# A change to a kernel

A Trainium2 kernel in raw Bass for eight cores. Each change is traced through the code before it is run; then its result is given, and at the end why.

## The inputs

From the reference program:

~~~python
kernel_name = 'mk_hybrid_d1_jaxref_r8_d0d799'
~~~

The reference program's inputs, by name, type and shape, before any split over the cores:

~~~text
L0_attn_a_x: float32 [4, 512, 256]
L0_attn_a_Wq_sem: float32 [128, 256]
L0_attn_a_Wk_sem: float32 [128, 256]
L0_attn_a_Wq_geo: float32 [128, 256]
L0_attn_a_Wk_geo: float32 [128, 256]
L0_attn_a_Wv: float32 [256, 256]
L0_attn_a_Wo: float32 [256, 256]
L0_attn_b_Wqg: float32 [256, 3072]
L0_attn_b_Wkv: float32 [256, 3072]
L0_attn_b_Wo: float32 [2048, 256]
L0_attn_b_ls_iaw: float32 [16]
L0_attn_b_ls_hws: float32 [16]
L0_ffn_w1: float32 [704, 256]
L0_ffn_w2: float32 [704, 256]
L0_ffn_w3: float32 [256, 704]
~~~

## The kernel

This version passes the check below. Parts that the changes do not touch are left out, as marked.

~~~python
from contextlib import ExitStack
import concourse.bass as bass
from concourse import mybir
F32 = mybir.dt.float32
F32R = mybir.dt.float32r
BF16 = mybir.dt.bfloat16
ALU = mybir.AluOpType
ACT = mybir.ActivationFunctionType
AX = mybir.AxisListType
P = 128
B, S, DM = 4, 512, 256
NCORES = 8
HALVES = NCORES // B
OWN = S // HALVES
TB, TO = S // P, OWN // P
KD = DM // P
H = 16
DH = 16
NG, GH = 4, 4
HALF = DH // 2
MROWS = 2
KROWS = 3 * DH
MASKED = -1e30
DK, DV = 64, 128
NPAIR = H // 2
PW = 2 * (DK + 2 * DV)
KC, VC, GC = 0, 2 * DK, 2 * DK + 2 * DV
QW = 2 * 2 * DK
FF = 704
NF = -(-FF // P)
# ... lines 31 to 38 stand in the diff
            return ctx.enter_context(nc.sbuf_tensor(name, shape, dt))
        def sem(name):
            return ctx.enter_context(nc.semaphore(name))
        xres = sb("xres", [P, TB, DM])
        xT_hi = sb("xT_hi", [P, KD, S], F32R)
        xT_lo = sb("xT_lo", [P, KD, S], F32R)
        big_hi = sb("big_hi", [P, 1536], F32R)
        big_lo = sb("big_lo", [P, 1536], F32R)
        wv_hi = sb("wv_hi", [P, KD, DM], F32R)
        wv_lo = sb("wv_lo", [P, KD, DM], F32R)
        woa_hi = sb("woa_hi", [P, KD, DM], F32R)
# ... lines 50 to 60 stand in the diff
        rstd = sb("rstd", [P, TB])
        expo = sb("expo", [P, 16])
        eps = sb("eps", [P, TB])
        xn = sb("xn", [P, TB, DM])
        ls_sb = sb("ls_sb", [P, 2, H])
        head = sb("head", [P, 4, H])
        own_sb = sb("own_sb", [P, 2])
        own_ident = sb("own_ident", [P, HALVES, P])
        asum = sb("asum", [P, 3])
        total = sb("total", [P, 3])
        thr = sb("thr", [P, 3, 3])
        mx = sb("mx", [P, GH * TB])
        m2 = sb("m2", [P, MROWS * GH * TB], F32R)
        mT = sb("mT", [MROWS * GH * TB, P])
# ... lines 75 to 79 left out
        w12_raw = ffn_raw[:, 0:2 * KD * FP].rearrange("p (w k f) -> p w k f", w=2, k=KD)
        w3_raw = ffn_raw[:, 2 * KD * FP:].rearrange("p (f c) -> p f c", f=NF)
        raw = (w12_raw[:, 0], w12_raw[:, 1], w3_raw)
        quantized = (w12q[:, 0], w12q[:, 1], w3q[:, :, :])
        U = sa("U", [P, 2 * GH * 1280])
# ... lines 85 to 92 stand in the diff
        qs = sa("qs", [P, NG, GH, S], F32R)
        ks = sa("ks", [P, NG, GH, S], F32R)
        region.close()
        w_raw = [sb(f"w_raw{i}", [P, KD * PW + 2 * DM]) for i in range(2)]
# ... lines 97 to 133 left out
        ninv = sb("ninv", [P, 2, TO])
        norm = sb("norm", [P, 4, 2, TO])
# ... lines 136 to 154 stand in the diff
            "p2_mm", "p2_exp", "pv_mm", "ot_copied", "ot_tr", "den_inv", "att_set", "at_tr", "at_hi", "at_lo", "oa_mm", "x_a"))
        (up_mm, sig_set, hid_set, hi_set, lo_set, dn_mm, dn_half, x_f) = (sem(n) for n in (
            "up_mm", "sig_set", "hid_set", "hi_set", "lo_set", "dn_mm", "dn_half", "x_f"))
        (ls_exp, r_set, ident_set, own_tr, own_hi, own_lo, res_pick, res_set) = (sem(n) for n in (
            "ls_exp", "r_set", "ident_set", "own_tr", "own_hi", "own_lo", "res_pick", "res_set"))
        (w_hi_set, w_lo_set, qw_in, qw_hi_set, qw_lo_set) = (sem(n) for n in (
            "w_hi_set", "w_lo_set", "qw_in", "qw_hi_set", "qw_lo_set"))
        (k_mm, q_mm, kv_mm, g_mm, kss_mm, qt_mm, sim_mm, agg_mm, ss_mm, o_mm) = (sem(n) for n in (
            "k_mm", "q_mm", "kv_mm", "g_mm", "kss_mm", "qt_mm", "sim_mm", "agg_mm", "ss_mm", "o_mm"))
        (ksq_set, k_hi_set, k_lo_set, qsq_set, v_copied, vsq_set, silu_set, gate_set) = (sem(n) for n in (
            "ksq_set", "k_hi_set", "k_lo_set", "qsq_set", "v_copied", "vsq_set", "silu_set", "gate_set"))
        (qred_set, qmax_set, qpow_set, qr_set, qn_set, qt_hi, qt_lo, q_zero) = (sem(n) for n in (
            "qred_set", "qmax_set", "qpow_set", "qr_set", "qn_set", "qt_hi", "qt_lo", "q_zero"))
        (kmax_set, vred_set, vmax_set, kpow_set, vpow_set, bias_set, scale_set) = (sem(n) for n in (
            "kmax_set", "vred_set", "vmax_set", "kpow_set", "vpow_set", "bias_set", "scale_set"))
        (relu_set, attn_set, agg2_set, gated_set, g_hi_set, g_lo_set) = (sem(n) for n in (
            "relu_set", "attn_set", "agg2_set", "gated_set", "g_hi_set", "g_lo_set"))
        (nsq_set, npow_set, norm_set, weight_set, tanh_set, factor_set, x_b) = (sem(n) for n in (
            "nsq_set", "npow_set", "norm_set", "weight_set", "tanh_set", "factor_set", "x_b"))
        block = ctx.enter_context(nc.Block())
        P1_BANKS = [(0, (3,)), (1, (0, 2)), (6, (1,))]
# ... lines 176 to 182 stand in the diff
        def out_bank(n):
            return ZB if n < H - 1 else XB
        AGG_BANKS = [7, 5]
        KSS_BANK, KSS_AT = 5, OWN
        NSS_BANK, NSS_AT = 7, OWN
# ... lines 188 to 191 left out
        FFN_TOK = (S, OWN)
        def ln_rows(u):
            return xres if u < 3 else res
        def ln_out(u):
            return (xT_hi, xT_lo) if u < 3 else (xo_hi, xo_lo)
        def ln_half(u, h):
            n = LN_TILES[u] // 2
# ... lines 199 to 242 stand in the diff
                    sp.wait_ge(w_hi_set, 2 * (p - 1))
                    sp.wait_ge(w_lo_set, 4 * (p - 1))
                sp.dma_start(w_raw[p % 2][:, :], wb[p]).then_inc(wb_in[p % 2], 16)
                if p % 2 == 0:
                    if p:
                        sp.wait_ge(qw_hi_set, p // 2)
                        sp.wait_ge(qw_lo_set, p // 2)
                    sp.dma_start(qw_raw[:, :], wq[p // 2]).then_inc(qw_in, 16)
            for t in range(TO):
                sp.wait_ge(x_f, 2 + t + 1)
                sp.dma_start(out[t * P:(t + 1) * P, :], res[:, t, :]).then_inc(y_out, 16)
            sp.wait_ge(y_out, TO * 16)
        @block.gpsimd
        def _(pool):
# ... lines 257 to 262 stand in the diff
                    tiles, _, done = ln_half(u, h)
                    at = slice(tiles.start, tiles.stop)
                    pool.wait_ge(ln_mv, done)
                    pool.tensor_tensor(varied[:, at], mv[:, at, 1], eps[:, at], ALU.add).then_inc(ln_eps, 1)
# ... lines 267 to 290 stand in the diff
            def low_weights(p, first, n):
                for c in range(first, first + n):
                    if c == first or c == 3:
                        pool.wait_ge(w_hi_set, 2 * p + (2 if c == 3 else 1))
                    if c < 3:
                        at = slice(c * 512, min((c + 1) * 512, KD * PW))
                        pool.tensor_tensor(w_lo[p % 2][:, at], w_raw[p % 2][:, at], w_hi[p % 2][:, at].bitcast(F32),
                                           ALU.subtract).then_inc(w_lo_set, 1)
                    else:
                        pool.tensor_tensor(wo_lo[:, p % 3].rearrange("p h c -> p (h c)"), w_raw[p % 2][:, KD * PW:],
                                           wo_hi[:, p % 3].rearrange("p h c -> p (h c)").bitcast(F32), ALU.subtract).then_inc(w_lo_set, 1)
# ... lines 302 to 362 left out
                    query_norms(p + 2)
            ln_rstd_of(3)
# ... lines 365 to 375 stand in the diff
                    n = tokens.stop - tokens.start
                    act.wait_ge(ln_tp, 2 * u + h + 1)
# ... lines 378 to 419 stand in the diff
            def ot_out(k):
                act.wait_ge(pv_mm, k + 1)
                if k >= 2:
                    act.wait_ge(ot_tr, k - 1)
                act.activation(OTs[:, k % 2], bank[OT_BANK], ACT.Copy).then_inc(ot_copied, 1)
            def attended_high(c):
# ... lines 426 to 441 stand in the diff
            act.activation(head[:, 3, :], ls_sb[:, 1, :], ACT.Exp).then_inc(ls_exp, 1)
            act.preload_act_table(ACT.Sigmoid)
# ... lines 444 to 558 left out
        def _(dve):
# ... lines 560 to 566 left out
            def ln_norm(u):
                for h in range(2):
# ... lines 569 to 572 left out
                    for t in tiles:
                        dve.tensor_scalar(xn[:, t, :], ln_rows(u)[:, t, :], mv[:, t, 0:1], rstd[:, t:t + 1],
                                          ALU.subtract, ALU.mult).then_inc(ln_xn, 1)
            def ln_low(u):
                hi, lo = ln_out(u)
                for h in range(2):
                    tokens = ln_half(u, h)[1]
                    n = tokens.stop - tokens.start
# ... lines 581 to 626 stand in the diff
                dve.wait_ge(p1_red, 12 * (k + 1))
                if k >= 1:
                    dve.wait_ge(m_tr, k)
                dve.tensor_scalar(m2[:, 0:n], mx[:, :], -1.0, None, ALU.mult).then_inc(m_split, 1)
                dve.wait_ge(m_split, 2 * k + 1)
                dve.scalar_tensor_tensor(m2[:, n:2 * n], mx[:, :], -1.0, m2[:, 0:n].bitcast(F32), ALU.mult, ALU.subtract).then_inc(m_split, 1)
            def normalise(k):
                ot = bank[TR_BANK].rearrange("p (t g c) -> p t g c", t=TB, g=GH)
                dve.wait_ge(ot_tr, k + 1)
                if k >= 1:
                    dve.wait_ge(att_set, k)
                dve.reciprocal(rden[:, :, :], ot[:, :, :, DH:DH + 1].rearrange("p t g o -> p t (g o)")).then_inc(den_inv, 1)
                dve.wait_ge(den_inv, k + 1)
                dve.tensor_tensor(att[:, :, k * GH * DH:(k + 1) * GH * DH].rearrange("p t (g d) -> p t g d", g=GH), ot[:, :, :, 0:DH],
                                  rden[:, :, :].rearrange("p t (g o) -> p t g o", o=1).broadcast_to([P, TB, GH, DH]),
                                  ALU.mult).then_inc(att_set, 1)
# ... lines 643 to 663 stand in the diff
                rows = xres[:, 2 * r:2 * r + 2, :]
                dve.tensor_tensor(rows, bank[OUT_BANKS[r]].rearrange("p (t c) -> p t c", t=2), rows, ALU.add).then_inc(x_a, 1)
# ... lines 666 to 670 left out
            dve.tensor_scalar(head[:, 0, :], head[:, 0, :], 1.0, None, ALU.add).then_inc(r_set, 1)
# ... lines 672 to 871 left out
        def _(pe):
            def ln_transpose(u):
                for h in range(2):
                    tiles, _, done = ln_half(u, h)
                    pe.wait_ge(ln_xn, done)
                    for k in range(KD):
                        for i, t in enumerate(tiles):
                            c = (k * len(tiles) + i) * P
                            last = pe.transpose(bank[LN_BANKS[u][h]][:, c:c + P], xn[:, t, k * P:(k + 1) * P], ident)
                    last.then_inc(ln_tp, 1)
            def split_product(to, left, right):
                for i, (a, b) in enumerate(((0, 0), (0, 1), (1, 0))):
# ... lines 884 to 969 stand in the diff
                    pe.wait_ge(at_lo, k // 2)
                for t in range(TB):
                    last = pe.transpose(bank[TR_BANK][:, t * P:(t + 1) * P], OTs[:, k % 2, t * P:(t + 1) * P], ident)
                last.then_inc(ot_tr, 1)
            def transpose_attended(c):
                pe.wait_ge(att_set, 2 * c + 2)
# ... lines 976 to 996 stand in the diff
                    for i, (x_t, w) in enumerate(((xT_hi, woa_hi), (xT_hi, woa_lo), (xT_lo, woa_hi))):
                        last = pe.matmul(bank[OUT_BANKS[r]][:, (t % 2) * DM:(t % 2 + 1) * DM], x_t[:, c, t * P:(t + 1) * P], w[:, c, :],
                                         start=(c == 0 and t % 2 == 0 and i == 0), stop=(c == KD - 1 and i == 2), skip_group_check=True)
                if c == KD - 1:
                    last.then_inc(oa_mm, 1)
            transpose_values(NG - 1)
# ... lines 1003 to 1007 left out
            def ffn_pe(v):
# ... lines 1009 to 1020 left out
                def down(f):
                    n = NF * v + f
                    pe.wait_ge(lo_set, n + 1)
                    for h in range(2):
                        tiles = ln_half(2 * v + 1, h)[0]
                        for j, t in enumerate(tiles):
                            for i, part in enumerate((big_hi, big_lo)):
                                last = pe.matmul(bank[DOWN_BANKS[h]][:, j * DM:(j + 1) * DM],
                                                 part[:, (f % 3) * S + t * P:(f % 3) * S + (t + 1) * P], w3q[:, f, :],
                                                 start=(f == 0 and j == 0 and i == 0), stop=(f == NF - 1 and i == 1),
                                                 skip_group_check=True)
# ... lines 1032 to 1100 left out
            def key_squares(p):
# ... lines 1102 to 1104 left out
                for j in range(TB):
                    at = KSS_AT + 2 * j
# ... lines 1107 to 1117 left out
            def similarities(p, hh, i):
# ... lines 1119 to 1128 left out
                for j in (2 * i, 2 * i + 1):
                    to = bank[SIM_BANKS[i]][:, (j % 2) * OWN:(j % 2 + 1) * OWN]
# ... lines 1131 to 1146 left out
            def output_squares(p):
                pe.wait_ge(agg2_set, 2 * p + 2)
                pe.wait_ge(gated_set, 2 * p + 1)
                for hh in range(2):
                    for t in range(TO):
                        at = NSS_AT + TO * hh + t
                        last = pe.matmul(bank[NSS_BANK][:, at:at + 1], agg2[hh][:, t * P:(t + 1) * P], ones[:, 0:1], start=True, stop=True)
                last.then_inc(ss_mm, 1)
            def project_out(p, hh):
                n = 2 * p + hh
                to = bank[out_bank(n)]
# ... lines 1158 to 1207 left out
def laid_out(inputs):
# ... lines 1209 to 1211 left out
    heads = GH * group + member
    plain, swapped = heads * HALF + d, heads * HALF + (d + HALF // 2) % HALF
    wqk = np.concatenate([a["L0_attn_a_Wq_sem"].T[:, plain], a["L0_attn_a_Wq_geo"].T[:, plain], a["L0_attn_a_Wq_geo"].T[:, swapped],
# ... lines 1215 to 1220 left out
    consts = np.concatenate([np.eye(P), np.where(i[None, :] > i[:, None], MASKED, 0.0), np.ones((P, P)),
# ... lines 1222 to 1229 left out
    w12 = np.zeros((2, DM, FP), np.float32)
    w12[:, :, :FF] = a["L0_ffn_w1"].T, a["L0_ffn_w2"].T
    w3 = np.zeros((FP, DM), np.float32)
# ... lines 1233 to 1250 left out
~~~

## The check

Each version is built for the chip and then run in the instruction-level simulator with its race detector on. The run must end, and the outputs must be finite and agree with the reference within bounds. A version can fail by a data race, a semaphore race, a deadlock, NaN or inf, wrong values, a read of memory that it has not written, or a refusal by the build. The simulator fills memory that was never written with NaN and refuses most reads of bytes that still belong to an earlier tile.

## Change 1, to the kernel above

~~~diff
--- before.py
+++ after.py
@@ -31,8 +31,6 @@
 FP = NF * P
 LN_EPS, Q_EPS, NORM_EPS = 1e-5, 1e-8, 1e-12
 def program(nc, x, consts, own, wqk, wv, wo_a, w12, w3, wb, wq, ls, out):
-    scratch = nc.dram_tensor("qk_parts", (2, NG, 2 * DH, GH * S), F32, kind="Internal").ap()
-    mscratch = nc.dram_tensor("max_parts", (NG, MROWS * GH * TB, P), F32, kind="Internal").ap()
     ctx = ExitStack()
     with ctx:
         def sb(name, shape, dt=F32):
@@ -50,11 +48,14 @@
         woa_lo = sb("woa_lo", [P, KD, DM], F32R)
         w12q = sb("w12q", [P, 2, KD, FP], F32R)
         w3q = sb("w3q", [P, NF, DM], F32R)
-        cst = sb("cst", [P, 3, P])
-        ident, mask32, ones = (cst[:, i, :] for i in range(3))
+        ident = sb("ident", [P, P])[:, :]
+        ones = sb("ones", [P, P])[:, :]
+        maskrow = sb("maskrow", [P, S])
         headsum = sb("headsum", [P, 2])
         ident_b = sb("ident_b", [P, P], BF16)
         mask_b = sb("mask_b", [P, P], BF16)
+        masked = sb("masked", [P, 2, 1280])
+        zero = sb("zero", [P, 1])
         stats = sb("stats", [P, TB, 6])
         mv = sb("mv", [P, TB, 2])
         varied = sb("varied", [P, TB])
@@ -85,8 +86,8 @@
         PT = U[:, :].rearrange("p (b g c) -> p b g c", b=2, g=GH)
         wqk_raw, wv_raw, woa_raw = U[:, 0:1536], U[:, 1536:2048], U[:, 2048:2560]
         trig = U[:, 2560:3584].rearrange("p (i t) -> p i t", i=2)
-        rot = U[:, 3584:5632].rearrange("p (s y t) -> p s y t", s=2, y=2)
-        parts = U[:, 5632:9728].rearrange("p (s a y t) -> p s a y t", s=2, a=2, y=2)
+        rot = U[:, 3584:5632].rearrange("p (q y t) -> p q y t", q=2, y=2)
+        parts = U[:, 5632:9728].rearrange("p (q a y t) -> p q a y t", q=2, a=2, y=2)
         vg = sa("vg", [P, TB, H, 2 * DH])
         OTs = sa("OTs", [P, 2, S])
         att = sa("att", [P, TB, DM])
@@ -136,19 +137,21 @@
         psum = ctx.enter_context(nc.psum_tensor("psum", [P, 8 * 512], F32))
         bank = [psum[:, i * 512:(i + 1) * 512] for i in range(8)]
         x_in = [sem(f"x_in{h}") for h in range(2)]
-        (const_in, wqk_in, trig_in, wv_in, ffn_in, woa_in, ls_in, y_out) = (sem(n) for n in (
-            "const_in", "wqk_in", "trig_in", "wv_in", "ffn_in", "woa_in", "ls_in", "y_out"))
-        (half_set, bf_const, wa_hi, wa_lo) = (sem(n) for n in ("half_set", "bf_const", "wa_hi", "wa_lo"))
+        (ident_in, mask_in, ones_in, trig_in, wv_in, woa_in, ls_in, y_out) = (sem(n) for n in (
+            "ident_in", "mask_in", "ones_in", "trig_in", "wv_in", "woa_in", "ls_in", "y_out"))
+        wqk_in = [sem(f"wqk_in{k}") for k in range(KD)]
+        ffn_in = [sem(f"ffn_in{w}") for w in range(3)]
+        (half_set, warm_set, mask_zero, bf_const, qs_zero, wq_hi, wq_lo0, wq_lo1, wa_hi, wa_lo) = (sem(n) for n in (
+            "half_set", "warm_set", "mask_zero", "bf_const", "qs_zero", "wq_hi", "wq_lo0", "wq_lo1", "wa_hi", "wa_lo"))
         (as_done, as_tot, tot_out, thr_set, below_set, wq_set) = (sem(n) for n in (
             "as_done", "as_tot", "tot_out", "thr_set", "below_set", "wq_set"))
         (ln_stats, ln_mv, ln_eps, ln_rstd, ln_xn, ln_tp, ln_hi, ln_lo) = (sem(n) for n in (
             "ln_stats", "ln_mv", "ln_eps", "ln_rstd", "ln_xn", "ln_tp", "ln_hi", "ln_lo"))
-        (pj_mm, pj_t, pj_rot, pj_hi, pj_lo, v_mm, v_out, vg_pad, ks_ones, qs_zero) = (sem(n) for n in (
-            "pj_mm", "pj_t", "pj_rot", "pj_hi", "pj_lo", "v_mm", "v_out", "vg_pad", "ks_ones", "qs_zero"))
-        pj_out = [sem(f"pj_out{g}") for g in range(NG)]
+        (pj_mm, pj_t, pj_rot, pj_hi, pj_lo, v_mm, v_out, vg_pad, ks_ones) = (sem(n) for n in (
+            "pj_mm", "pj_t", "pj_rot", "pj_hi", "pj_lo", "v_mm", "v_out", "vg_pad", "ks_ones"))
         stack_in = [sem(f"stack_in{g}") for g in range(NG)]
-        (p1_mm, p1_red, m_split, m_tr, m_copied, m_out) = (sem(n) for n in (
-            "p1_mm", "p1_red", "m_split", "m_tr", "m_copied", "m_out"))
+        (p1_mm, p1_red, m_split, m_tr, m_copied) = (sem(n) for n in (
+            "p1_mm", "p1_red", "m_split", "m_tr", "m_copied"))
         m_in = [sem(f"m_in{k}") for k in range(NG)]
         wb_in = [sem(f"wb_in{i}") for i in range(2)]
         (p2_mm, p2_exp, pv_mm, ot_copied, ot_tr, den_inv, att_set, at_tr, at_hi, at_lo, oa_mm, x_a) = (sem(n) for n in (
@@ -176,7 +179,15 @@
         P2_BANKS = [(2, (0,)), (3, (1, 3)), (4, (2,))]
         P2_AT = [0, 512, 1024, 896]
         OT_BANK, TR_BANK = 5, 7
-        V_BANKS, OUT_BANKS = [2, 3], [2, 3]
+        V_BANKS, OUT_BANKS = [0, 1], [2, 3]
+        PJ_BANKS = ((2, 3, 4), (5, 6, 7))
+        STEPS = NG * GH
+        LAG = 6
+        STACKED = 12 * 16
+        def split_view(w, k, q):
+            return w[:, k * 768 + q * 384:k * 768 + (q + 1) * 384].rearrange("p (y s c) -> p y s c", y=3, s=2)
+        def wqk_of(k, q):
+            return wqk_raw[:, k * 768:(k + 1) * 768].rearrange("p (s y q c) -> p q y s c", s=2, y=3, q=2)[:, q]
         DOWN_BANKS = [4, 7]
         V_AT, XB, YB, ZB = 0, 2, 3, 4
         SIM_BANKS = [5, 6]
@@ -199,44 +210,50 @@
             return range(n * h, n * (h + 1)), slice(n * P * h, n * P * (h + 1)), LN_BEFORE[u] + n * (h + 1)
         def wcols(w, k, c, n):
             return w[:, k * PW + c:k * PW + c + n]
+        def stack_rows(eng, g, s):
+            q, at = g // 2, 64 * s + 32 * (g % 2)
+            slots = ((0, 2), (1,)) if s == 0 else ((0, 1), (2,))
+            for a in range(2):
+                for y in (1, 0):
+                    if a == 0:
+                        eng.wait_ge(pj_hi, 2 * q + (1 if y else 2))
+                    else:
+                        eng.wait_ge(pj_lo, 2 * q + (1 if y else 2))
+                    for slot in slots[a]:
+                        row = slot * DH + y * HALF
+                        eng.dma_start((qs, ks)[s][row:row + HALF, g, :, :].rearrange("p h t -> p (h t)").bitcast(F32),
+                                      parts[at:at + 32, q, a, y]).then_inc(stack_in[g], 16)
         @block.sync
         def _(sp):
             for h in range(2):
                 tiles = ln_half(0, h)[0]
                 sp.dma_start(xres[:, tiles.start:tiles.stop, :],
                              x.rearrange("(t p) c -> p t c", p=P)[:, tiles.start:tiles.stop, :]).then_inc(x_in[h], 16)
-            sp.dma_start(cst[:, :, :], consts[:, 0:3 * P].rearrange("p (i c) -> p i c", i=3)).then_inc(const_in, 16)
-            sp.dma_start(wqk_raw.rearrange("p (k c) -> p k c", k=KD),
-                         wqk.rearrange("(k p) c -> p k c", p=P)).then_inc(wqk_in, 16)
+            sp.dma_start(ident, consts[:, 0:P]).then_inc(ident_in, 16)
+            for k in range(KD):
+                sp.dma_start(wqk_raw[:, k * 768:(k + 1) * 768], wqk[k * P:(k + 1) * P, :]).then_inc(wqk_in[k], 16)
             sp.dma_start(trig, consts[:, 3 * P:3 * P + 2 * S].rearrange("p (i c) -> p i c", i=2)).then_inc(trig_in, 16)
+            sp.dma_start(ones, consts[:, 2 * P:3 * P]).then_inc(ones_in, 16)
             sp.dma_start(wv_raw.rearrange("p (k c) -> p k c", k=KD),
                          wv.rearrange("(k p) c -> p k c", p=P)).then_inc(wv_in, 16)
-            for w in range(2):
-                sp.dma_start(w12_raw[:, w], w12[w].rearrange("(k p) f -> p k f", p=P)).then_inc(ffn_in, 16)
-            sp.dma_start(w3_raw, w3.rearrange("(f p) c -> p f c", p=P)).then_inc(ffn_in, 16)
+            sp.wait_ge(mask_zero, 1)
+            sp.dma_start(maskrow[:, S - P:S], consts[:, P:2 * P]).then_inc(mask_in, 16)
             sp.dma_start(woa_raw.rearrange("p (k c) -> p k c", k=KD),
                          wo_a.rearrange("(k p) c -> p k c", p=P)).then_inc(woa_in, 16)
+            sp.wait_ge(ks_ones, 2)
+            sp.wait_ge(qs_zero, 2)
+            sp.dma_start(w12_raw[:, 0], w12[0].rearrange("(k p) f -> p k f", p=P)).then_inc(ffn_in[0], 16)
+            stack_rows(sp, 0, 0)
+            stack_rows(sp, 1, 0)
+            stack_rows(sp, 1, 1)
+            for g in (2, 3):
+                stack_rows(sp, g, 0)
+                stack_rows(sp, g, 1)
+            sp.dma_start(w12_raw[:, 1], w12[1].rearrange("(k p) f -> p k f", p=P)).then_inc(ffn_in[1], 16)
+            sp.dma_start(w3_raw, w3.rearrange("(f p) c -> p f c", p=P)).then_inc(ffn_in[2], 16)
             sp.dma_start(ls_sb[:, :, :], ls).then_inc(ls_in, 16)
             sp.dma_start(own_sb[:, :], own).then_inc(ls_in, 16)
             sp.dma_start(headsum[:, :], consts[:, 3 * P + 2 * S:3 * P + 2 * S + 2]).then_inc(ls_in, 16)
-            for s in range(2):
-                sp.wait_ge(pj_lo, 2 * (s + 1))
-                for g in range(NG):
-                    sp.dma_start(scratch[s, g].rearrange("(a y d) (h t) -> (d h) (a y) t", a=2, y=2, h=GH),
-                                 parts[32 * g:32 * (g + 1), s].rearrange("p a y t -> p (a y) t")).then_inc(pj_out[g], 16)
-            sp.wait_ge(ks_ones, 1)
-            sp.wait_ge(qs_zero, 3)
-            for g in range(NG):
-                sp.wait_ge(pj_out[g], 2 * 16)
-                for s, slot, first, n in ((0, 0, 0, 2), (1, 0, 0, 1), (1, 1, 0, 2), (0, 2, 0, 1)):
-                    sp.dma_start((qs, ks)[s][slot * DH:(slot + n) * DH, g, :, :].rearrange("p h t -> p (h t)").bitcast(F32),
-                                 scratch[s, g, first * DH:(first + n) * DH, :]).then_inc(stack_in[g], 16)
-            for k in range(NG):
-                sp.wait_ge(m_copied, k + 1)
-                sp.dma_start(mscratch[k], mT[:, :]).then_inc(m_out, 16)
-                sp.wait_ge(m_out, 16 * (k + 1))
-                sp.dma_start(qs[KROWS:KROWS + MROWS, k, :, :].rearrange("p h t -> p (h t)").bitcast(F32),
-                             mscratch[k].rearrange("(a r) c -> a (r c)", a=MROWS)).then_inc(m_in[k], 16)
             sp.wait_ge(wq_set, 3)
             for p in range(NPAIR):
                 if p >= 2:
@@ -257,6 +274,11 @@
             pool.memset(expo[:, 0:8], -0.5).then_inc(half_set, 1)
             pool.memset(expo[:, 8:16], -0.25).then_inc(half_set, 1)
             pool.memset(eps[:, :], LN_EPS).then_inc(half_set, 1)
+            pool.memset(maskrow[:, 0:S - P], 0.0).then_inc(mask_zero, 1)
+            pool.memset(vg[:, :, :, :], 0.0).then_inc(vg_pad, 1)
+            pool.wait_ge(vg_pad, 1)
+            pool.memset(vg[:, :, :, DH:DH + 1], 1.0).then_inc(vg_pad, 1)
+            pool.memset(ks[:, 2:NG, :, :].bitcast(F32), 1.0).then_inc(ks_ones, 1)
             pool.wait_ge(half_set, 3)
             def ln_rstd_of(u):
                 for h in range(2):
@@ -267,24 +289,30 @@
                     pool.wait_ge(ln_eps, 2 * u + h + 1)
                     pool.tensor_tensor(rstd[:, at], varied[:, at], expo[:, at], ALU.pow).then_inc(ln_rstd, 1)
             ln_rstd_of(0)
-            pool.wait_ge(ln_rstd, 2)
-            pool.memset(ks[:, :, :, :].bitcast(F32), 1.0).then_inc(ks_ones, 1)
-            pool.wait_ge(ks_ones, 1)
-            pool.memset(qs[:, 2:NG, :, :].bitcast(F32), 0.0).then_inc(qs_zero, 1)
-            pool.wait_ge(qs_zero, 3)
-            pool.memset(vg[:, :, :, :], 0.0).then_inc(vg_pad, 1)
-            pool.wait_ge(vg_pad, 1)
-            pool.memset(vg[:, :, :, DH:DH + 1], 1.0).then_inc(vg_pad, 1)
-            pool.wait_ge(tot_out, 1)
-            pool.tensor_scalar(thr[:, 0, :], total[:, :], 1.0 / (FF * DM), Q_EPS, ALU.mult, ALU.add).then_inc(thr_set, 1)
-            pool.wait_ge(thr_set, 1)
-            pool.tensor_scalar(thr[:, 1, :], thr[:, 0, :], 0.5, None, ALU.mult).then_inc(thr_set, 1)
-            pool.tensor_scalar(thr[:, 2, :], thr[:, 0, :], -0.5, None, ALU.mult).then_inc(thr_set, 1)
-            pool.wait_ge(thr_set, 3)
+            for k in range(KD):
+                pool.wait_ge(wq_hi, KD + k + 1)
+                pool.tensor_tensor(split_view(big_lo, k, 1), wqk_of(k, 1), split_view(big_hi, k, 1).bitcast(F32),
+                                   ALU.subtract).then_inc(wq_lo1, 1)
+            pool.wait_ge(wa_hi, 1)
+            pool.tensor_tensor(wv_lo[:, :, :].rearrange("p k c -> p (k c)"), wv_raw,
+                               wv_hi[:, :, :].rearrange("p k c -> p (k c)").bitcast(F32), ALU.subtract).then_inc(wa_lo, 1)
+            pool.wait_ge(wa_hi, 2)
+            pool.tensor_tensor(woa_lo[:, :, :].rearrange("p k c -> p (k c)"), woa_raw,
+                               woa_hi[:, :, :].rearrange("p k c -> p (k c)").bitcast(F32), ALU.subtract).then_inc(wa_lo, 1)
+            def thresholds():
+                pool.wait_ge(tot_out, 1)
+                pool.tensor_scalar(thr[:, 0, :], total[:, :], 1.0 / (FF * DM), Q_EPS, ALU.mult, ALU.add).then_inc(thr_set, 1)
+                pool.wait_ge(thr_set, 1)
+                pool.tensor_scalar(thr[:, 1, :], thr[:, 0, :], 0.5, None, ALU.mult).then_inc(thr_set, 1)
+                pool.tensor_scalar(thr[:, 2, :], thr[:, 0, :], -0.5, None, ALU.mult).then_inc(thr_set, 1)
+                pool.wait_ge(thr_set, 3)
+            def below(w):
+                pool.tensor_scalar(quantized[w], raw[w], thr[:, 2, w:w + 1], None, ALU.is_lt).then_inc(below_set, 1)
+            thresholds()
             for w in range(3):
-                pool.tensor_scalar(quantized[w], raw[w], thr[:, 2, w:w + 1], None, ALU.is_lt).then_inc(below_set, 1)
+                below(w)
             pool.wait_ge(ls_in, 3 * 16)
-            pool.wait_ge(const_in, 16)
+            pool.wait_ge(ident_in, 16)
             for i in range(HALVES):
                 pool.tensor_scalar(own_ident[:, i, :], ident, own_sb[:, i:i + 1], None, ALU.mult).then_inc(ident_set, 1)
             ln_rstd_of(1)
@@ -365,11 +393,15 @@
         @block.scalar
         def _(act):
             act.preload_act_table(ACT.Exp)
-            act.wait_ge(const_in, 16)
-            act.activation(ident_b[:, :], ident, ACT.Copy).then_inc(bf_const, 1)
-            act.activation(mask_b[:, :], mask32, ACT.Copy).then_inc(bf_const, 1)
-            act.wait_ge(wqk_in, 16)
-            act.activation(big_hi[:, :], wqk_raw, ACT.Copy).then_inc(wa_hi, 1)
+            act.wait_ge(warm_set, 2)
+            for i in range(2):
+                act.activation(qs[:, 2 * i:2 * i + 2].rearrange("p k h t -> p (k h t)"), zero[:, :].broadcast_to([P, 2 * GH * S]),
+                               ACT.Copy).then_inc(qs_zero, 1)
+            for q in range(2):
+                for k in range(KD):
+                    if q == 0:
+                        act.wait_ge(wqk_in[k], 16)
+                    act.activation(split_view(big_hi, k, q), wqk_of(k, q), ACT.Copy).then_inc(wq_hi, 1)
             def ln_high(u):
                 for h in range(2):
                     tokens = ln_half(u, h)[1]
@@ -378,42 +410,52 @@
                     act.activation(ln_out(u)[0][:, :, tokens], bank[LN_BANKS[u][h]][:, 0:KD * n].rearrange("p (k t) -> p k t", k=KD),
                                    ACT.Copy).then_inc(ln_hi, 1)
             ln_high(0)
+            act.wait_ge(mask_in, 16)
+            act.activation(ident_b[:, :], ident, ACT.Copy).then_inc(bf_const, 1)
+            act.activation(mask_b[:, :], maskrow[:, S - P:S], ACT.Copy).then_inc(bf_const, 1)
             act.wait_ge(wv_in, 16)
             act.activation(wv_hi[:, :, :].rearrange("p k c -> p (k c)"), wv_raw, ACT.Copy).then_inc(wa_hi, 1)
             def sum_weights(w):
-                act.wait_ge(ffn_in, 3 * 16)
+                act.wait_ge(ffn_in[w], 16)
                 act.activation(quantized[w], raw[w], ACT.Abs, accum_out=asum[:, w:w + 1]).then_inc(as_done, 1)
-            for s in range(2):
-                act.wait_ge(pj_mm, 3 * s + 1)
-                act.activation(parts[:, s, 0, 0].bitcast(F32R), bank[2 + 3 * s], ACT.Copy).then_inc(pj_hi, 1)
-                act.wait_ge(pj_rot, s + 1)
-                act.activation(parts[:, s, 0, 1].bitcast(F32R), rot[:, s, 1], ACT.Copy).then_inc(pj_hi, 1)
-            for w in range(3):
-                sum_weights(w)
-            act.wait_ge(as_tot, 1)
-            act.activation(total[:, :], bank[1][:, 0:3], ACT.Copy).then_inc(tot_out, 1)
+            def parts_high(q):
+                act.wait_ge(pj_rot, q + 1)
+                act.activation(parts[:, q, 0, 1].bitcast(F32R), rot[:, q, 1], ACT.Copy).then_inc(pj_hi, 1)
+                act.wait_ge(pj_mm, 3 * q + 3)
+                act.activation(parts[:, q, 0, 0].bitcast(F32R), bank[PJ_BANKS[q][2]], ACT.Copy).then_inc(pj_hi, 1)
+            parts_high(0)
+            stack_rows(act, 0, 1)
+            parts_high(1)
+            act.wait_ge(vg_pad, 2)
+            for i in range(2):
+                act.wait_ge(v_mm, i + 1)
+                act.activation(vg[:, 2 * i:2 * i + 2, :, 0:DH], bank[V_BANKS[i]].rearrange("p (t h d) -> p t h d", t=2, d=DH),
+                               ACT.Copy).then_inc(v_out, 1)
             act.wait_ge(woa_in, 16)
             act.activation(woa_hi[:, :, :].rearrange("p k c -> p (k c)"), woa_raw, ACT.Copy).then_inc(wa_hi, 1)
-            act.wait_ge(vg_pad, 2)
-            for t in range(TB):
-                act.wait_ge(v_mm, t + 1)
-                act.activation(vg[:, t, :, 0:DH], bank[V_BANKS[t % 2]][:, 0:DM].rearrange("p (h d) -> p h d", d=DH),
-                               ACT.Copy).then_inc(v_out, 1)
+            sum_weights(0)
             def max_out(k):
                 act.wait_ge(m_tr, k + 1)
                 if k >= 1:
-                    act.wait_ge(m_out, 16 * k)
+                    act.wait_ge(m_in[k - 1], 16)
                 act.activation(mT[:, :], bank[TR_BANK][0:MROWS * GH * TB, 0:P], ACT.Copy).then_inc(m_copied, 1)
-            def exps(k, g):
+                act.wait_ge(m_copied, k + 1)
+                act.wait_ge(p1_red, 12 * (k + 1))
+                act.dma_start(qs[KROWS:KROWS + MROWS, k, :, :].rearrange("p h t -> p (h t)").bitcast(F32), mT[:, :]).then_inc(m_in[k], 16)
+            def exps(u):
+                k, g = divmod(u, GH)
                 for j in range(3):
-                    act.wait_ge(p2_mm, 12 * k + 3 * g + j + 1)
+                    act.wait_ge(p2_mm, 3 * u + j + 1)
                     if g == 0 and j == 0:
                         if k >= 2:
                             act.wait_ge(pv_mm, k - 1)
-                        elif k == 0:
-                            act.wait_ge(wa_lo, 3)
+                        elif k == 1:
                             for q in range(NG):
-                                act.wait_ge(pj_out[q], 2 * 16)
+                                act.wait_ge(stack_in[q], STACKED)
+                        else:
+                            act.wait_ge(wa_lo, 2)
+                            act.wait_ge(wq_lo1, KD)
+                            act.wait_ge(pj_lo, 4)
                     n = (512, 512, 256)[j]
                     act.activation(PT[:, k % 2, g, 512 * j:512 * j + n], bank[2 + j][:, 0:n], ACT.Exp,
                                    scale=float(DH) ** -0.5).then_inc(p2_exp, 1)
@@ -426,16 +468,20 @@
                 act.wait_ge(at_tr, c + 1)
                 act.activation(xT_hi[:, c, :], bank[TR_BANK], ACT.Copy).then_inc(at_hi, 1)
             max_out(0)
-            for k in range(NG + 2):
-                if k >= 2:
-                    ot_out(k - 2)
-                if k + 1 < NG:
-                    max_out(k + 1)
-                for g in range(GH):
-                    if k < NG:
-                        exps(k, g)
-                    if k == 4 and g == 2:
-                        attended_high(0)
+            for u in range(STEPS):
+                exps(u)
+                if u % 4 == 2 and u // 4 + 1 < NG:
+                    max_out(u // 4 + 1)
+                if u in (8, 9):
+                    sum_weights(u - 7)
+                if u == 12:
+                    act.wait_ge(as_tot, 1)
+                    act.activation(total[:, :], bank[0][:, 0:3], ACT.Copy).then_inc(tot_out, 1)
+                if u % 4 == 2 and u >= 6:
+                    ot_out((u - 6) // 4)
+                if u == 13:
+                    attended_high(0)
+            ot_out(NG - 1)
             attended_high(1)
             act.wait_ge(ls_in, 3 * 16)
             act.activation(head[:, 0, :], ls_sb[:, 0, :], ACT.Exp).then_inc(ls_exp, 1)
@@ -581,46 +627,49 @@
                     dve.wait_ge(ln_hi, 2 * u + h + 1)
                     dve.tensor_tensor(lo[:, :, tokens], bank[LN_BANKS[u][h]][:, 0:KD * n].rearrange("p (k t) -> p k t", k=KD),
                                       hi[:, :, tokens].bitcast(F32), ALU.subtract).then_inc(ln_lo, 1)
-            dve.memset(qs[:, 0, :, :].bitcast(F32), 0.0).then_inc(qs_zero, 1)
+            dve.memset(xT_lo[:, 0, :].bitcast(F32), 0.0).then_inc(warm_set, 1)
+            dve.memset(zero[:, :], 0.0).then_inc(warm_set, 1)
+            dve.memset(ks[:, 0:2, :, :].bitcast(F32), 1.0).then_inc(ks_ones, 1)
             for h in range(2):
                 dve.wait_ge(x_in[h], 16)
                 ln_stat(0, h)
             ln_norm(0)
-            dve.wait_ge(wa_hi, 1)
-            dve.tensor_tensor(big_lo[:, :], wqk_raw, big_hi[:, :].bitcast(F32), ALU.subtract).then_inc(wa_lo, 1)
+            for k in range(KD):
+                dve.wait_ge(wq_hi, k + 1)
+                dve.tensor_tensor(split_view(big_lo, k, 0), wqk_of(k, 0), split_view(big_hi, k, 0).bitcast(F32),
+                                  ALU.subtract).then_inc(wq_lo0, 1)
             ln_low(0)
-            dve.memset(qs[:, 1, :, :].bitcast(F32), 0.0).then_inc(qs_zero, 1)
             dve.wait_ge(trig_in, 16)
-            for s in range(2):
-                dve.wait_ge(pj_mm, 3 * s + 2)
-                dve.tensor_tensor(rot[:, s, 0], bank[3 + 3 * s], trig[:, 0], ALU.mult).then_inc(pj_t, 1)
-                dve.wait_ge(pj_mm, 3 * s + 3)
-                dve.tensor_tensor(rot[:, s, 1], bank[4 + 3 * s], trig[:, 1], ALU.mult).then_inc(pj_t, 1)
-                dve.wait_ge(pj_t, 2 * s + 2)
-                dve.tensor_tensor(rot[:, s, 1], rot[:, s, 1], rot[:, s, 0], ALU.add).then_inc(pj_rot, 1)
-                dve.wait_ge(pj_hi, 2 * s + 1)
-                dve.tensor_tensor(parts[:, s, 1, 0].bitcast(F32R), bank[2 + 3 * s], parts[:, s, 0, 0], ALU.subtract).then_inc(pj_lo, 1)
-                dve.wait_ge(pj_hi, 2 * s + 2)
-                dve.tensor_tensor(parts[:, s, 1, 1].bitcast(F32R), rot[:, s, 1], parts[:, s, 0, 1], ALU.subtract).then_inc(pj_lo, 1)
-            dve.wait_ge(wa_hi, 2)
-            dve.tensor_tensor(wv_lo[:, :, :].rearrange("p k c -> p (k c)"), wv_raw,
-                              wv_hi[:, :, :].rearrange("p k c -> p (k c)").bitcast(F32), ALU.subtract).then_inc(wa_lo, 1)
-            dve.wait_ge(wa_hi, 3)
-            dve.tensor_tensor(woa_lo[:, :, :].rearrange("p k c -> p (k c)"), woa_raw,
-                              woa_hi[:, :, :].rearrange("p k c -> p (k c)").bitcast(F32), ALU.subtract).then_inc(wa_lo, 1)
+            for q in range(2):
+                geo, swapped, plain = (bank[i] for i in PJ_BANKS[q])
+                dve.wait_ge(pj_mm, 3 * q + 1)
+                dve.tensor_tensor(rot[:, q, 0], geo, trig[:, 0], ALU.mult).then_inc(pj_t, 1)
+                dve.wait_ge(pj_mm, 3 * q + 2)
+                dve.tensor_tensor(rot[:, q, 1], swapped, trig[:, 1], ALU.mult).then_inc(pj_t, 1)
+                dve.wait_ge(pj_t, 2 * q + 2)
+                dve.tensor_tensor(rot[:, q, 1], rot[:, q, 1], rot[:, q, 0], ALU.add).then_inc(pj_rot, 1)
+                dve.wait_ge(pj_hi, 2 * q + 1)
+                dve.tensor_tensor(parts[:, q, 1, 1].bitcast(F32R), rot[:, q, 1], parts[:, q, 0, 1], ALU.subtract).then_inc(pj_lo, 1)
+                dve.wait_ge(pj_hi, 2 * q + 2)
+                dve.tensor_tensor(parts[:, q, 1, 0].bitcast(F32R), plain, parts[:, q, 0, 0], ALU.subtract).then_inc(pj_lo, 1)
             def ternary(w):
                 dve.wait_ge(below_set, w + 1)
                 dve.scalar_tensor_tensor(quantized[w], raw[w], thr[:, 1, w:w + 1], quantized[w].bitcast(F32),
                                          ALU.is_gt, ALU.subtract).then_inc(wq_set, 1)
-            def row_max(k, g):
+            def row_max(n):
+                g = n % GH
                 for j, (to, its) in enumerate(P1_BANKS):
-                    dve.wait_ge(p1_mm, 12 * k + 3 * g + j + 1)
-                    if g == 0 and j == 0 and k >= 1:
-                        dve.wait_ge(m_split, 2 * k)
+                    dve.wait_ge(p1_mm, 3 * n + j + 1)
+                    if g == 0 and j == 0 and n:
+                        dve.wait_ge(m_split, 2 * (n // GH))
+                    if j == 0 and n >= 2:
+                        dve.wait_ge(p1_red, 3 * (n - 1))
                     c = 0
                     for it in its:
-                        last = dve.reduce_max(mx[:, TB * g + it:TB * g + it + 1], bank[to][:, c:c + (it + 1) * P], AX.X)
-                        c += (it + 1) * P
+                        w, at = (it + 1) * P, (0, 128, 384, 768)[it]
+                        last = dve.tensor_tensor_reduce(masked[:, n % 2, at:at + w], bank[to][:, c:c + w], maskrow[:, S - w:S], 1.0, -3.0e38,
+                                                        ALU.add, ALU.max, mx[:, TB * g + it:TB * g + it + 1])
+                        c += w
                     last.then_inc(p1_red, 1)
             def split_max(k):
                 n = GH * TB
@@ -643,21 +692,20 @@
             def attended_low(c):
                 dve.wait_ge(at_hi, c + 1)
                 dve.tensor_tensor(xT_lo[:, c, :], bank[TR_BANK], xT_hi[:, c, :].bitcast(F32), ALU.subtract).then_inc(at_lo, 1)
-            for k in range(-2, NG + 2):
-                for g in range(GH):
-                    if k + 2 < NG:
-                        row_max(k + 2, g)
-                    if k == -2 and g == 3:
-                        split_max(0)
-                if -2 < k and k + 2 < NG:
-                    split_max(k + 2)
-                if k + 2 == NG - 1:
-                    for w in range(3):
-                        ternary(w)
-                if k >= 2:
-                    normalise(k - 2)
-                if k == 3:
-                    attended_low(0)
+            dve.wait_ge(mask_in, 16)
+            for n in range(STEPS):
+                row_max(n)
+                if n % GH == GH - 1:
+                    split_max(n // GH)
+                if n == 14:
+                    normalise(0)
+            normalise(1)
+            ternary(0)
+            attended_low(0)
+            ternary(1)
+            normalise(2)
+            ternary(2)
+            normalise(3)
             attended_low(1)
             for r in range(2):
                 dve.wait_ge(oa_mm, r + 1)
@@ -884,86 +932,95 @@
                     for k in range(KD):
                         last = pe.matmul(to, left(k)[a], right(k)[b], start=(i == 0 and k == 0), stop=(i == 2 and k == KD - 1))
                 return last
-            pe.wait_ge(qs_zero, 1)
+            pe.wait_ge(warm_set, 1)
             for _ in range(16):
-                pe.matmul(bank[TR_BANK], qs[:, 0, 0, 0:P], qs[:, 0, 0, :], start=True, stop=True)
+                pe.matmul(bank[TR_BANK], xT_lo[:, 0, 0:P], xT_lo[:, 0, :], start=True, stop=True)
             def keep_warm(n, to):
                 for _ in range(n):
                     pe.matmul(bank[to], woa_hi[:, 0, 0:P], woa_hi[:, :, :].rearrange("p k c -> p (k c)"), start=True, stop=True)
-            pe.wait_ge(const_in, 16)
+            pe.wait_ge(ident_in, 16)
             ln_transpose(0)
+            def project_parts(q):
+                for m, y in enumerate((1, 2, 0)):
+                    to = bank[PJ_BANKS[q][m]]
+                    for i, (w, xt) in enumerate(((big_hi, xT_hi), (big_hi, xT_lo), (big_lo, xT_hi))):
+                        if q == 0 and m == 0:
+                            pe.wait_ge((ln_hi, ln_lo, wq_lo0)[i], 2)
+                        if q == 1 and m == 0 and i == 2:
+                            pe.wait_ge(wq_lo1, KD)
+                        for k in range(KD):
+                            if m == 0 and i == 0:
+                                pe.wait_ge(wq_hi, KD * q + k + 1)
+                            c = k * 768 + q * 384 + y * P
+                            last = pe.matmul(to, w[:, c:c + P], xt[:, k, :], start=(i == 0 and k == 0), stop=(i == 2 and k == KD - 1))
+                    last.then_inc(pj_mm, 1)
+            project_parts(0)
+            project_parts(1)
             pe.wait_ge(wa_lo, 1)
-            pe.wait_ge(ln_lo, KD)
-            for s in range(2):
-                for m in range(3):
-                    c = (3 * s + m) * P
-                    split_product(bank[2 + 3 * s + m],
-                                  lambda k: (big_hi[:, k * 768 + c:k * 768 + c + P], big_lo[:, k * 768 + c:k * 768 + c + P]),
-                                  lambda k: (xT_hi[:, k, :], xT_lo[:, k, :])).then_inc(pj_mm, 1)
-            pe.wait_ge(as_done, 3)
-            pe.matmul(bank[1][:, 0:3], ones, asum[:, :], start=True, stop=True).then_inc(as_tot, 1)
-            pe.wait_ge(wa_lo, 2)
-            pe.wait_ge(pj_lo, 4)
             for t in range(TB):
-                if t >= 2:
-                    pe.wait_ge(v_out, t - 1)
-                split_product(bank[V_BANKS[t % 2]][:, 0:DM],
-                              lambda k: (xT_hi[:, k, t * P:(t + 1) * P], xT_lo[:, k, t * P:(t + 1) * P]),
-                              lambda k: (wv_hi[:, k, :], wv_lo[:, k, :])).then_inc(v_mm, 1)
-            pe.wait_ge(tot_out, 1)
-            pe.wait_ge(bf_const, 2)
-            def scores1(k, g):
+                last = split_product(bank[V_BANKS[t // 2]][:, (t % 2) * DM:(t % 2 + 1) * DM],
+                                     lambda k: (xT_hi[:, k, t * P:(t + 1) * P], xT_lo[:, k, t * P:(t + 1) * P]),
+                                     lambda k: (wv_hi[:, k, :], wv_lo[:, k, :]))
+                if t % 2:
+                    last.then_inc(v_mm, 1)
+            def scores1(n):
+                k, g = divmod(n, GH)
                 if g == 0:
-                    pe.wait_ge(stack_in[k], 4 * 16)
+                    pe.wait_ge(stack_in[k], STACKED)
+                if n == 0:
+                    pe.wait_ge(v_out, 2)
+                    pe.wait_ge(pj_t, 4)
                 for j, (to, its) in enumerate(P1_BANKS):
-                    n = 12 * k + 3 * g + j
-                    if n >= 3:
-                        pe.wait_ge(p1_red, n - 2)
+                    if n:
+                        pe.wait_ge(p1_red, 3 * n + j - 2)
                     to, c = bank[to], 0
                     for it in its:
-                        pe.matmul(to[:, c:c + (it + 1) * P], qs[:, k, g, it * P:(it + 1) * P], ks[:, k, g, 0:(it + 1) * P],
-                                  start=True, stop=False, skip_group_check=True)
-                        last = pe.matmul(to[:, c + it * P:c + (it + 1) * P], ident_b[:, :], mask_b[:, :], start=False, stop=True,
-                                         skip_group_check=True)
+                        last = pe.matmul(to[:, c:c + (it + 1) * P], qs[:, k, g, it * P:(it + 1) * P],
+                                         ks[:, k, g, 0:(it + 1) * P], start=True, stop=True)
                         c += (it + 1) * P
                     last.then_inc(p1_mm, 1)
-            def scores2(k, g):
+            def scores2(u):
+                k, g = divmod(u, GH)
                 if g == 0:
                     pe.wait_ge(m_in[k], 16)
                     if k == 0:
-                        pe.wait_ge(v_out, TB)
+                        pe.wait_ge(bf_const, 2)
                 for j, (to, jts) in enumerate(P2_BANKS):
-                    n = 12 * k + 3 * g + j
-                    if n >= 3:
-                        pe.wait_ge(p2_exp, n - 2)
+                    if u:
+                        pe.wait_ge(p2_exp, 3 * u + j - 2)
                     to, c = bank[to], 0
                     for jt in jts:
                         w = S - jt * P
                         pe.matmul(to[:, c:c + w], ks[:, k, g, jt * P:(jt + 1) * P], qs[:, k, g, jt * P:S],
                                   start=True, stop=False, skip_group_check=True)
-                        last = pe.matmul(to[:, c:c + P], mask_b[:, :], ident_b[:, :], start=False, stop=True, skip_group_check=True)
                         c += w
-                    last.then_inc(p2_mm, 1)
-            def values(k, jt, heads):
-                if jt == 0:
-                    pe.wait_ge(p2_exp, 12 * k + 3 * heads[-1] + 3)
-                if jt == 0 and heads[0] == 0 and k >= 1:
+                    n = len(jts)
+                    diagonals = to[:, 0:P] if n == 1 else to.rearrange("p (b c) -> p b c", c=P)[:, 0:4:3, :]
+                    pe.matmul(diagonals, mask_b[:, :], ident_b[:, :] if n == 1 else ident_b[:, :].rearrange(
+                        "p (o c) -> p o c", o=1).broadcast_to([P, 2, P]), start=False, stop=True,
+                              skip_group_check=True).then_inc(p2_mm, 1)
+            def values(k, i):
+                pe.wait_ge(p2_exp, 3 * GH * (k + 1))
+                if i == 0 and k >= 1:
                     pe.wait_ge(ot_copied, k)
-                for g in heads:
+                for jt in (2 * i, 2 * i + 1):
                     w = S - jt * P
-                    last = pe.matmul(bank[OT_BANK][2 * DH * g:2 * DH * (g + 1), jt * P:S], vg[:, jt, GH * k + g, :],
-                                     PT[:, k % 2, g, P2_AT[jt]:P2_AT[jt] + w], start=(jt == 0), stop=(jt == TB - 1),
-                                     skip_group_check=True)
-                if jt == TB - 1 and heads[-1] == GH - 1:
+                    for g in range(GH):
+                        last = pe.matmul(bank[OT_BANK][2 * DH * g:2 * DH * (g + 1), jt * P:S], vg[:, jt, GH * k + g, :],
+                                         PT[:, k % 2, g, P2_AT[jt]:P2_AT[jt] + w], start=(jt == 0), stop=(jt == TB - 1),
+                                         skip_group_check=True)
+                if i:
                     last.then_inc(pv_mm, 1)
             def transpose_max(k):
                 pe.wait_ge(m_split, 2 * k + 2)
                 if k >= 1:
                     pe.wait_ge(m_copied, k)
+                if k == NG - 1:
+                    pe.wait_ge(att_set, 1)
                 pe.transpose(bank[TR_BANK][0:MROWS * GH * TB, 0:P], m2[:, :].bitcast(F32), ident).then_inc(m_tr, 1)
             def transpose_values(k):
                 pe.wait_ge(ot_copied, k + 1)
-                pe.wait_ge(m_copied, NG)
+                pe.wait_ge(m_copied, min(NG, NG - 1 + k))
                 if k >= 1:
                     pe.wait_ge(att_set, k)
                 if k >= 2:
@@ -976,21 +1033,24 @@
                 for t in range(TB):
                     last = pe.transpose(bank[TR_BANK][:, t * P:(t + 1) * P], att[:, t, c * P:(c + 1) * P], ident)
                 last.then_inc(at_tr, 1)
-            for k in range(-2, NG + 1):
-                for step in range(2 * GH):
-                    if k + 2 < NG and step % 2 == 0:
-                        scores1(k + 2, step // 2)
-                    if 0 <= k < NG and step % 2 == 1:
-                        scores2(k, step // 2)
-                    if 1 <= k and step >= 1:
-                        for at in (step - 1, step) if step == 2 * GH - 1 else (step - 1,):
-                            values(k - 1, at // 2, (0, 1) if at % 2 == 0 else (2, 3))
-                    if k + 1 < NG and k >= -1 and step == 0:
-                        transpose_max(k + 1)
-                    if k >= 2 and step == 2:
-                        transpose_values(k - 2)
-                    if k == 3 and step == 6:
-                        transpose_attended(0)
+            for n in range(STEPS + LAG + 2):
+                if n < STEPS:
+                    scores1(n)
+                if 0 <= n - LAG < STEPS:
+                    scores2(n - LAG)
+                if n >= GH and n % GH == 0 and n // GH <= NG:
+                    transpose_max(n // GH - 1)
+                if n >= 10 and n % GH == 2:
+                    values((n - 10) // GH, 0)
+                if n >= 11 and n % GH == 3:
+                    values((n - 11) // GH, 1)
+                if n >= 13 and n % GH == 1:
+                    transpose_values((n - 13) // GH)
+                if n == 18:
+                    pe.wait_ge(as_done, 3)
+                    pe.wait_ge(p1_red, 3 * STEPS)
+                    pe.matmul(bank[0][:, 0:3], ones, asum[:, :], start=True, stop=True).then_inc(as_tot, 1)
+                    transpose_attended(0)
             def attention_out(c, r):
                 pe.wait_ge(at_lo, c + 1)
                 for t in (2 * r, 2 * r + 1):
~~~

### Trace

1. Diff in order.
   - DRAM scratch is removed.
   - `cst` becomes `ident`, `ones`, `maskrow`; `masked` and `zero` are new.
   - `rot`/`parts` are indexed by q.
   - Load semaphores are split up.
   - `V_BANKS` becomes 0,1; `PJ_BANKS`, `STEPS`=16, `LAG`=6, `STACKED`=192 are new.
   - `stack_rows` does SBUF-to-SBUF DMAs on SP and ACT.
   - Pool takes some low-part subtractions and memsets.
   - ACT zeroes `qs`, issues the max DMA and runs `exps(u)` by step.
   - DVE masks inside `tensor_tensor_reduce`.
   - PE is reordered; `scores1` loses its mask matmul, and `scores2` gets one mask matmul per bank after all its score matmuls.

2. Space. Persistent tensors printed:
   - xres 4096, xT 8192, big 12288, wv and woa 8192, w12q 12288, w3q 6144 give 51200.
   - ident, ones and maskrow add 3072; headsum and the bf16 pair 520; masked and zero 10244; stats to eps 240; xn 4096; ls/head/own_sb 392; own_ident 1024; asum/total/thr 60; mx/m2/mT 704. Sum 71552.
   - Regional: U 40960, vg 8192, OTs 4096, att 4096, qs and ks 65536, and ffn_raw at least 4608·4 = 18432. Sum 141312.
   - Together 212864 against 208 KiB = 212992. `rden` is 64 more, giving 212928.
   
   It fits by 64 bytes if nothing is padded. The allocation lines of ffn_raw and rden, and the allocator's padding, are not visible. This remains a risk.

3. Stacking count. For s=0, `slots` is ((0,2),(1,)): 3 slots × 2 y = 6 DMAs. s=1 also gives 6. Per g this is 12·16 = 192 = `STACKED`. Group 0 is split between SP (s=0) and ACT (s=1), and its sole waits are for all 192. Source [32,512] and destination [8,2048] both hold 16384 elements; row d·4+h maps to row d, column h·512. Whether the builder accepts unequal shapes is not visible. `qs_zero` 2 and `ks_ones` 2 are awaited by SP. ACT's DMAs write `ks` after `pj_hi`, without waiting on `ks_ones`. Is the memset ordered? For g=0 it is DVE's `ks[:, 0:2]`, which precedes DVE's `pj_rot` on a strict FIFO; ACT waits for `pj_lo` from the same later DVE stream. Ordered.

4. Projection layout. `wqk_of` turns columns (s y q c) into (y s c), so partition = 64s + c and group g%2 starts at 32·(g%2). This matches `at = 64 * s + 32 * (g % 2)`. y=(1,2,0) goes to banks (2,3,4), then (5,6,7): geo, swapped, plain, as DVE unpacks them. `pj_mm` 3q+1, +2, +3 match the three uses.

5. Bank handover.
   - V uses banks 0,1 and finishes with `v_mm` 1,2; `scores1(0)` waits for `v_out` 2, covering banks 0,1, and `pj_t` 4, covering bank 6 and bank 5.
   - Bank 7 (plain, q=1) is read by ACT and DVE for `pj_hi`/`pj_lo` 4. `transpose_max(0)` waits for `m_split` 2, later on DVE's FIFO, and DVE had waited for `pj_hi` 4. Closed.
   - Two V tiles share a bank, each with its own start. The first group is complete when the second clears the bits, so nothing is lost.

6. Reuse of U. `exps(0)` to `exps(3)` write U 0:5120 (wqk_raw, wv_raw, woa_raw, trig, part of rot). `exps(0)` waits for `wa_lo` 2, `wq_lo1` 2 and `pj_lo` 4; the `wq_lo0` reads precede `pj_mm` through PE's wait. `exps(4)` to `exps(7)` write 5120:10240, covering parts, after every `stack_in[q]` reaches 192. No reader is left.

7. Row max. Widths 128, 256, 384, 512 sit at 0, 128, 384, 768, ending at 1280. `maskrow[:, S - w:S]` puts the triangular mask on the last 128 columns, which is the diagonal block. One input is PSUM and one SBUF, legal for VectorE. For n=2, `masked[:, 0]` waits for `p1_red` 3, all of n=0; for n=15, 42, all of n=13. PE's reuse: n=1, j=0 waits for 1; n=15, j=2 waits for 45. All exact. `mask_in` follows `mask_zero` on SP, so every byte is written.

8. Max DMA. `max_out(k)` waits for `m_copied` k+1 and `p1_red` 12(k+1), so every `scores1` read of `qs[:, k]` with its zero rows has finished before rows 48:50 change. `scores2` waits for `m_in[k]`. The next overwrite of `mT` waits for `m_in[k-1]`. Ordered.

9. Is there a cycle?
   - PE n=6 `scores2(0)` needs `m_in[0]`, from ACT's `max_out(0)` after `transpose_max(0)` at n=4.
   - n=10 `scores2(4)` needs `max_out(1)`, after `exps(2)` (n=8) and `transpose_max(1)` (n=8).
   - n=13 `transpose_values(0)` needs `m_copied` 3 and `ot_copied` 1, both from ACT u=6, whose scores come at n=12 and whose values come at n=11.
   - n=16 `transpose_max(3)` needs `att_set` 1: DVE normalises after n=14.
   - n=18 needs `as_done` 3 (ACT u=9) and `att_set` 2; ACT at u=12 needs `as_tot` from n=18, after `scores2(12)` is issued.
   
   The order always advances.

10. `scores2`, per bank of `P2_BANKS`. Bank 2, jt=0: score matmul with `start=True`, 512 columns, then the mask matmul with `start=False` on 0:128 adds. Bank 4, jt=2: the same. Bank 3, jts (1,3), is different:
    - jt=1: `to[:, 0:384]`, `start=True`; bits set on 0:384.
    - jt=3: `to[:, 384:512]`, `start=True`.
    - Then one matmul on `to.rearrange(...)[:, 0:4:3, :]`, columns 0:128 and 384:512, `start=False`.
    
    The two blocks are the right diagonals. Does the mask still add on columns 0:128? The Trainium skill's PSUM page states that a first matmul clears the written bits of the whole 2 KiB bank over the quadrants it writes, whichever columns it covers. Both matmuls write all 128 partitions, so jt=3 clears the bits of 0:384. Its own 384:512 are then set.

11. Consequence. A matmul without `first_mm` overwrites where the bit is clear. So columns 0:128 of bank 3 receive just `mask_b` × identity: 0 on allowed pairs and about -1e30 on forbidden ones. The scores minus the max are lost. Columns 128:384 keep their data, because clearing affects bits only. The old code issued each mask matmul before the next start, so its sum was complete. `skip_group_check=True` silences the group check, and no line seeds or re-sets the bits.

12. Size of the error. `exps` turns the block into exp(0)=1 for every allowed pair of queries 128..255 with keys 128..255, in all 16 heads. The right numerator is exp(score−max), at most about 1 and generally smaller. Numerator and denominator stay finite, since -1e30 gives 0. Attention in that token block is skewed toward uniform weights. This happens on every schedule.

13. The remaining places. `values` covers jt 0,1 then 2,3, with starts at jt=0 per 32-partition quadrant, which are independent. The `as_tot` matmul into bank 0 waits for `p1_red` 48. `ternary` waits for each `below_set`. Nothing there fails.

14. Weighing. Unresolved risks are the 64-byte space margin and the unequal DMA shapes, both refusals if real. The certain fault on the printed lines is the second `start=True` in bank 3 before the combined mask matmul. The forecast is a completed run with finite but wrong values.

Verdict before the run: it gives wrong values (chance of passing: 7 in 100).

### Result

The version was refused by the build.

~~~text
AssertionError: ran out of SBUF while allocating tensor ks (dt.float32r[128, 4, 4, 512]); need 32768B, have 32480B (base=196864, top=229344)
  line 1308, in kernel: program(nc, out=out, **args)
  line 95, in program: ks = sa("ks", [P, NG, GH, S], F32R)
  line 79, in sa: return region.enter_context(nc.sbuf_tensor(name, shape, dt))
~~~

## Trying a fix

`ks` needs 32768 bytes, but between base 196864 and top 229344 only 32480 remain: 288 short. Step 2 summed the printed tensors and found 64 bytes to spare, without the padding or the allocator's actual base and top. The line that set it off is `masked`, 2·1280·4 = 10240 bytes that nothing printed reads. A repair must free 288 bytes below `ks`. `big_hi` and `big_lo` hold 1536 columns each and are idle after `project_parts(1)`; `p1_mm` follows their last reads, so they can take the discarded sums and keep both buffers. Two later faults are mended too: steps 10 and 11 name the second start in bank 3, and `ones_in` is never awaited before PE reads `ones` for `as_tot`.

~~~diff
--- before.py
+++ after.py
@@ -55,5 +55,4 @@
         ident_b = sb("ident_b", [P, P], BF16)
         mask_b = sb("mask_b", [P, P], BF16)
-        masked = sb("masked", [P, 2, 1280])
         zero = sb("zero", [P, 1])
         stats = sb("stats", [P, TB, 6])
@@ -668,5 +667,5 @@
                     for it in its:
                         w, at = (it + 1) * P, (0, 128, 384, 768)[it]
-                        last = dve.tensor_tensor_reduce(masked[:, n % 2, at:at + w], bank[to][:, c:c + w], maskrow[:, S - w:S], 1.0, -3.0e38,
+                        last = dve.tensor_tensor_reduce((big_hi, big_lo)[n % 2][:, at:at + w].bitcast(F32), bank[to][:, c:c + w], maskrow[:, S - w:S], 1.0, -3.0e38,
                                                         ALU.add, ALU.max, mx[:, TB * g + it:TB * g + it + 1])
                         c += w
@@ -993,5 +992,5 @@
                         w = S - jt * P
                         pe.matmul(to[:, c:c + w], ks[:, k, g, jt * P:(jt + 1) * P], qs[:, k, g, jt * P:S],
-                                  start=True, stop=False, skip_group_check=True)
+                                  start=(c == 0), stop=False, skip_group_check=True)
                         c += w
                     n = len(jts)
@@ -1049,4 +1048,5 @@
                 if n == 18:
                     pe.wait_ge(as_done, 3)
+                    pe.wait_ge(ones_in, 16)
                     pe.wait_ge(p1_red, 3 * STEPS)
                     pe.matmul(bank[0][:, 0:3], ones, asum[:, :], start=True, stop=True).then_inc(as_tot, 1)
~~~

Removing `masked` frees 10240 bytes against 288 missing. Each row maximum writes at most column 1279 of 1536. ACT waits for `p1_red` 48 before it can reach the later use of `big_hi`; the writer of `big_lo` is likely ordered behind that. With one start per bank, columns 384:512 find clear bits and overwrite, then the mask adds to both blocks. Remaining risks are the unequal DMA shapes, tensors allocated after the region, and left-out lines that still use removed names. Chance of passing: 66 in 100.

The patched version was refused by the build.

~~~text
DOES NOT COMPILE: [INTERNAL_ERROR] [NCC_INLA001] Unhandled exception with message: === BIR verification failed ===
Reason: Instruction output is consumed by FP32r matmult I-2170 but is not rounded to FP32r
Instruction: I-1228
Opcode: ISA
Instruction Source: (ISA: I-1228)Source Kernel "kernel:"File "kernel.py",line 669
Output index: 0
Argument AP:
Access Pattern: [[1536,128],[1,512]]
Offset: 768
Memory Location: {big_hi}@SB<0,28800>(128x6144)#Internal DebugInfo: <big_hi||[128, 1536]>
[cut]
~~~

### A second try, on top of the first

The first fault is gone: every tensor is placed. The first patch fell short in its choice of home. The message says that I-1228, writing 512 columns of `big_hi` at offset 768, feeds FP32r matmult I-2170 unrounded. Offset 768 with width 512 is `it == 3` of the `tensor_tensor_reduce`, whose output the patch bitcasts to F32 although `big_hi` serves F32R products. The discarded sums can have plain F32 storage. `xn` is F32, has 4·256 = 1024 columns, is read by the fp32 `ln_transpose`, and is idle from `ln_low(0)` until `ln_norm(1)`. It holds the 512-column block for both parities. `masked` then needs 2·768 columns, 6144 bytes in place of 10240, which frees 4096 against the missing 288 and leaves `big_hi` and `big_lo` alone.

~~~diff
--- before.py
+++ after.py
@@ -55,4 +55,5 @@
         ident_b = sb("ident_b", [P, P], BF16)
         mask_b = sb("mask_b", [P, P], BF16)
+        masked = sb("masked", [P, 2, 768])
         zero = sb("zero", [P, 1])
         stats = sb("stats", [P, TB, 6])
@@ -667,5 +668,6 @@
                     for it in its:
                         w, at = (it + 1) * P, (0, 128, 384, 768)[it]
-                        last = dve.tensor_tensor_reduce((big_hi, big_lo)[n % 2][:, at:at + w].bitcast(F32), bank[to][:, c:c + w], maskrow[:, S - w:S], 1.0, -3.0e38,
+                        summed = masked[:, n % 2, at:at + w] if it < 3 else xn[:, 2 * (n % 2):2 * (n % 2) + 2, :].rearrange("p t c -> p (t c)")
+                        last = dve.tensor_tensor_reduce(summed, bank[to][:, c:c + w], maskrow[:, S - w:S], 1.0, -3.0e38,
                                                         ALU.add, ALU.max, mx[:, TB * g + it:TB * g + it + 1])
                         c += w
~~~

No F32R matmul consumes `masked` or `xn`, so the rounding rule no longer applies. Blocks 0 to 2 end at 768, and block 3 takes half of `xn`. PE has finished reading `xn` before DVE passes `ln_low(0)`, and `split_max(3)` waits for `p1_red` 48 before `ln_norm(1)` rewrites it. The region fits with about 3800 bytes over. Remaining risks are the tensors placed after the region, which had more room last time, and races that no run has yet reached. Chance of passing: 77 in 100.

The patched version passed the check.

The run confirms that the patched version builds and passes, though it was not run on a chip. The space cure keeps the alternating buffers; it ties row maxima to `xn`, whose idle span rests on left-out lines. `start=(c == 0)` was not tested alone. "Two later faults" says more than the runs show. `bf_const` already puts PE behind `mask_in` 16, and the mask's load is issued on SP after that of `ones`, with the same 128 partitions. By the Trainium skill's DMA page each engine's count for the mask then lands after that engine's writes of `ones`.

## Why change 1 failed

A region's last large tensor gets only what persistent buffers, earlier regional ones and the DMA scratch leave; the Trainium skill's SBUF page subtracts 16 KiB for that scratch. Before the change, `cst` took 1536 bytes and row maxima needed no full-width output buffer beside `mx`, which left room. The first try met a second rule, the build's own: here a `tensor_tensor_reduce` output written into a tensor that FP32r matmuls consume, `big_hi`, had to be written rounded to that type.

The trace in hindsight. Step 2 went wrong. It formed the right printed sum, 212864, added 64 for `rden`, and wrote "It fits by 64 bytes if nothing is padded". Step 14 then left the margin as an unresolved risk and ranked the `start=True` fault first, although a refusal by the build comes before any value.

The step assumed exact byte packing and a limit of exactly 212992. The message's top is 32 bytes below 224 KiB. If each tensor is rounded to 32 bytes, likely here, the printed `headsum`, `zero`, `varied`, `rstd`, `eps`, `own_sb`, `asum`, `total` and `thr` alone gain 192 bytes, three times the margin. The second message places `big_hi` at 28800. If only the printed `xres`, `xT_hi` and `xT_lo` (12288 bytes) lie before it, the tensors begin at 16512, which is 128 bytes above the 16 KiB scratch. These 128 bytes, the 32 at the top and the 192 of rounding make 352; less the 64 of margin, that is the 288 bytes missing.

The bank 3 fault of steps 10 to 12 follows from the skill's zero-region rule, but no run showed its wrong values, since no version with the second start before the combined mask matmul was simulated. The patched version does not have it: the `jt` 3 matmul no longer clears the bits of columns 0 to 383.

To carry over. When a change adds an SBUF buffer beside tensors that nearly fill the partition, round each small tensor up (likely to 32 bytes), subtract the DMA scratch, and treat a margin of tens of bytes as a likely refusal, ranked before any fault in values. When a repair borrows another buffer, check which matmuls consume that buffer and in which type.
